# Group normalisation, eight-head self-attention and a projected shortcut over four images

A Trainium2 kernel in raw Bass, and a series of changes to it. Each change is traced through the code, then its result is given.

The kernel runs 96 chunks, each of 384 queries for one pair of heads in one image, and each chunk walks 18 key tiles of 128. The tensor engine interleaves four kinds of work: `score` accumulates into SL, `top` fills MX for a later chunk's maxima, `weigh` accumulates the weighted values in OB, and `slot` spreads the projections over the PJ banks. The scalar engine takes exponentials and upper halves, the vector engine takes maxima, the lower halves of queries and values and the final sums, GpSimd splits the exponentials into PLO, and the sync engine issues loads, transposes and stores. A prologue computes the first image's group-norm sums, transposes the weights through WB (banks of OB and MX) and projects the first block. Explicit semaphores order all of it, with counts computed from the tables `UNITS`, `PLACE`, `LEFT`, `UPPER` and `KCOUNT`.

## The inputs

The reference program's inputs, by name, type and shape:

~~~text
x: float32 [4, 512, 48, 48]
L0_conv_Wq: float32 [512, 512]
L0_conv_Wk: float32 [512, 512]
L0_conv_Wv: float32 [512, 512]
L0_conv_Wsc: float32 [512, 512]
L0_conv_gamma: float32 [1, 512, 1, 1]
~~~

## The kernel

This version passes the check below. Parts that the changes do not touch are left out, as marked.

~~~python
from contextlib import ExitStack
import concourse.bass as bass
from concourse import mybir
F32 = mybir.dt.float32
F16 = mybir.dt.float16
BF16 = mybir.dt.bfloat16
ALU = mybir.AluOpType
ACT = mybir.ActivationFunctionType
AX = mybir.AxisListType
P = 128
BATCH, C, N = 4, 512, 48 * 48
HEADS = 8
D = C // HEADS
CT = C // P
PAIRS = HEADS // 2
CH = 384
NCH = N // CH
QT = CH // P
MT = N // P
KT = N // CH
V1 = 2 * D + 1
AW = D + 1
OW = AW + 1
PB = 4
GROUP = C // 32
EPS = 1e-5
WS = 64.0
QS = 8.0
ONE = 256.0
SS = QS * QS
BLOCKS = BATCH * PAIRS
CHUNKS = BLOCKS * NCH
LAST = (BLOCKS - 1) * NCH
STEPS = CHUNKS * MT
TOPS = CHUNKS * MT
LEAD = MT + 4
LAG = 3
KH, DH, DL, QH, QL = range(5)
AHEAD = (("k", 0), ("k", 1), ("v", 0), ("k", 2), ("k", 3), ("v", 1), ("k", 4), ("k", 5), ("q", 0),
         ("v", 2), ("v", 3), ("q", 1), ("v", 4), ("v", 5), ("q", 2), ("q", 3), ("q", 4), ("q", 5))
FIRST = (("k", 0), ("k", 1), ("v", 0), ("k", 2), ("v", 1), ("k", 3), ("v", 2), ("k", 4), ("q", 0), ("k", 5))
BESIDE = (("q", 1), ("v", 3), ("v", 4), ("v", 5), ("q", 2), ("q", 3), ("q", 4), ("q", 5))
ORDER = (0, 2, 1, 3)
TURN = {w: i for i, w in enumerate(ORDER)}
BY_SCALAR = (0, 3)
STARTS = (0, 4, 9, 13)
SLOTS = (3, 3, 3, 3, 3, 2, 3, 2, 2, 3, 3, 3, 3, 3, 2, 3, 2, 2)
TERMS = 3 * CT
def block_of(k):
    b = max(i for i, at in enumerate(STARTS) if at <= k)
    lo = sum(SLOTS[STARTS[b]:k])
    return b, lo, lo + SLOTS[k]
def unit_in(J):
    if J < 0 or J >= 4 * CHUNKS:
        return None
    n, b = divmod(J, 4)
    if b == 0:
        return ("sc", n)
    if n >= LAST:
        return None
    g, c = divmod(n, NCH)
    kind, part = AHEAD[3 * c + b - 1]
    return (kind, g + 1, part)
def done_at(s):
    if s < 0:
        return None
    n, k = divmod(s, MT)
    if k + 1 != MT and k + 1 not in STARTS:
        return None
    return unit_in(4 * n + block_of(k)[0] - 1)
def root_unit(n, k):
    g, c = divmod(n, NCH)
    if k == MT - 1 and g % PAIRS == 1 and g // PAIRS + 1 < BATCH and c < 2:
        return ("r", g // PAIRS + 1, c)
    return None
def units():
    out = [(kind, 0, c) for kind, c in FIRST + BESIDE]
    out += [unit_in(J) for J in range(4 * CHUNKS) if unit_in(J)]
    out.append(("f", CHUNKS - 1))
    return out
UNITS = units()
PLACE = {u: i for i, u in enumerate(UNITS)}
LEFT = {u: i + 1 for i, u in enumerate(u for u in UNITS if u[0] != "k")}
UPPER = {u: i + 1 for i, u in enumerate(u for u in UNITS if u[0] in "qv")}
KCOUNT = {u: i + 1 for i, u in enumerate(u for u in UNITS if u[0] == "k")}
OPENING = len(FIRST) + len(BESIDE)
def build(nc, x, wq, wk, wv, wsc, gamma, out):
    ctx = ExitStack()
    with ctx:
        def sb(name, shape, dt):
            return ctx.enter_context(nc.sbuf_tensor(name, shape, dt))
        def sem(name):
            return ctx.enter_context(nc.semaphore(name))
        QK = sb("QK", [P, 2, 5, N], F16)
        V = sb("V", [P, 2, MT, 2 * V1], F16)
        X = sb("X", [P, 2, 2, CT, N], F16)
        WT = sb("WT", [P, 4, 2, CT, C], F16)
        PE32 = sb("PE32", [P, PB, 2 * CH], F32)
        PLO = sb("PLO", [P, PB, 2 * CH], F16)
        KF = sb("KF", [P, (MT + 1) * P], F32)
        DF = sb("DF", [P, 2, CH], F32)
# ... lines 102 to 107 left out
        CR = sb("CR", [P, QT, P], F16)
# ... lines 109 to 122 left out
        SL = ctx.enter_context(nc.psum_tensor("SL", [P, 2, 512], F32))
        MX = ctx.enter_context(nc.psum_tensor("MX", [P, 2, 512], F32))
        OB = ctx.enter_context(nc.psum_tensor("OB", [P, 2, 512], F32))
        PJ = ctx.enter_context(nc.psum_tensor("PJ", [P, 2, 512], F32))
        UB = (SL[:, 0, :], SL[:, 1, :], PJ[:, 0, :], PJ[:, 1, :])
# ... lines 128 to 131 left out
        WB = (OB[:, 0, :], MX[:, 0, :], MX[:, 1, :], OB[:, 1, :])
        def bank(u):
            i = PLACE[u]
            return UB[i % 4] if i < OPENING else PJ[:, (i - OPENING) % 2, :]
        def same_bank_before(u):
            i = PLACE[u]
            if i < 4:
                return None
            if i < OPENING:
                return UNITS[i - 4]
            return {PLACE[x] % 2: x for x in UNITS[OPENING - 4:OPENING] if PLACE[x] % 4 > 1}[(i - OPENING) % 2] \
                if i < OPENING + 2 else UNITS[i - 2]
        ROOTS = [(MX if b else PJ)[:, 1, CH:CH + CT] for b in range(BATCH)]
        s_const = sem("s_const")
        s_wld = [sem(f"s_wld{i}") for i in range(4)]
        s_gam = sem("s_gam")
        s_cc0 = sem("s_cc0")
        s_w = sem("s_w")
        s_wh = sem("s_wh")
        s_wf = sem("s_wf")
        s_x0 = [sem(f"s_x0{i}") for i in range(NCH)]
        s_pj = sem("s_pj")
# ... lines 154 to 160 left out
        s_dk = sem("s_dk")
        s_mx = sem("s_mx")
        s_mxf = sem("s_mxf")
        s_cc = sem("s_cc")
        s_score = sem("s_score")
        s_exp = sem("s_exp")
        s_rest = sem("s_rest")
        s_half = sem("s_half")
        s_av = sem("s_av")
        s_oe = sem("s_oe")
        s_rc = sem("s_rc")
        s_wt = sem("s_wt")
        s_ah = sem("s_ah")
        s_al = sem("s_al")
        s_at = sem("s_at")
        s_fh = sem("s_fh")
        s_restd = sem("s_restd")
        s_y = sem("s_y")
        s_fo = sem("s_fo")
# ... lines 180 to 200 left out
        def rows_of(n):
            g, c = divmod(n, NCH)
            b, j = divmod(g, PAIRS)
            return slice(b * C + j * P, b * C + (j + 1) * P), slice(c * CH, (c + 1) * CH)
        def stats_part(n, k):
            g, c = divmod(n, NCH)
            if g % PAIRS or g // PAIRS + 1 == BATCH or k not in (1, 5, 11, 15):
                return None
            return (g // PAIRS, c, (1, 5, 11, 15).index(k))
        def norm_piece(n):
            g, c = divmod(n, NCH)
            if g % PAIRS not in (1, 2) or g // PAIRS + 1 == BATCH or c < NCH // 2:
                return None
            return (g % PAIRS - 1) * (NCH // 2) + c - NCH // 2
        def norm_part(n, k, turns):
            g, c = divmod(n, NCH)
            if norm_piece(n) is None or k not in turns:
                return None
            return (g // PAIRS, norm_piece(n), turns.index(k))
        @block.sync
        def _(sp):
            def load_piece(b, p):
                rows = x[b * C:(b + 1) * C, :].rearrange("(t p) n -> p t n", p=P)
                sp.dma_start(gx[:, :, :], rows[:, :, p * CH:(p + 1) * CH]).then_inc(s_gx, 16)
            def load_x(n):
                rows, cols = rows_of(n)
                if n >= 3:
                    sp.wait_ge(s_st[n % 3], 16 * (n // 3))
                sp.dma_start(xr[:, n % 3, :], x[rows, cols]).then_inc(s_ld[n % 3], 16)
            def store(n):
                rows, cols = rows_of(n)
                sp.wait_ge(s_fo, n + 1)
                sp.dma_start(out[rows, cols], xr[:, n % 3, :]).then_inc(s_st[n % 3], 16)
            def shift_rows(n):
                sp.wait_ge(s_cc, 2 * n + 2)
                sp.dma_start_transpose(CR[:, :, :], c16[:, :, :].rearrange("p i n -> p (i n)")).then_inc(s_cr, 16)
            def results(n):
                sp.wait_ge(s_al, n + 1)
                sp.wait_ge(s_fo, n)
                sp.dma_start_transpose(back[:, :, :], half[:, :, :].rearrange("p l n -> p (l n)")).then_inc(s_at, 16)
# ... lines 241 to 280 left out
        def _(pe):
            PARTS3 = [(0, 0), (0, 1), (1, 0)]
            WEIGHT = {"k": 0, "q": 1, "sc": 3}
            def left(u):
                if u[0] != "k":
                    pe.wait_ge(s_pjd, LEFT[u])
                elif u[1]:
                    pe.wait_ge(s_df, KCOUNT[u])
                else:
                    pe.wait_ge(s_kh, KCOUNT[u])
            def project(u, lo=0, hi=6):
                kind, dst = u[0], bank(u)
                g, c = u[1], u[2]
                if lo == 0:
                    if same_bank_before(u):
                        left(same_bank_before(u))
                    pe.wait_ge(s_wf, CT * TURN[2 if kind == "v" else WEIGHT[kind]] + CT)
                    pe.wait_ge(s_gl, c + 1)
                terms = [(wp, p, t) for t in range(CT) for wp, p in PARTS3]
# ... lines 300 to 313 left out
                if hi == 6:
                    last.then_inc(s_pj, 1)
            def term(u, rows, i, a):
                kind, dst = u[0], bank(u)
# ... lines 318 to 326 left out
                return pe.matmul(dst[:, 0:CH], WT[rows, WEIGHT[kind], wp, t, j * P:(j + 1) * P],
                                 X[rows, b % 2, p, t, c * CH:(c + 1) * CH], **edge)
            def slot(J, i):
                begun, ended = unit_in(J), unit_in(J - 1)
                if begun and i == 0:
                    left(same_bank_before(begun))
                    if begun[0] == "k" and begun[1] % PAIRS == 0:
                        pe.wait_ge(s_gno, NCH * (begun[1] // PAIRS))
                if ended and i == 0:
                    pe.wait_ge(s_low, PLACE[ended] - OPENING + 1)
                low = (QT if begun[0] == "v" else 1) if begun else 0
                high = (QT if ended[0] == "v" else 1) if ended else 0
                for a in range(QT):
                    if a < low:
                        one = term(begun, slice(0, D), i, a)
                        if i == TERMS - 1 and a == low - 1:
                            one.then_inc(s_low, 1)
                    if a < high:
                        one = term(ended, slice(D, P), i, a)
                        if i == TERMS - 1 and a == high - 1:
                            one.then_inc(s_pj, 1)
            def root(b, part, U):
                pe.wait_ge(s_gv, 3 * b + 1 + part)
                if b:
                    pe.wait_ge(s_mxf, U)
                pe.matmul(ROOTS[b], gmat[:, :], gn_var if part else mv[:, :, 0], start=True, stop=True).then_inc(s_rt, 1)
            def turn(n):
                u = ("f", n)
                left(same_bank_before(u))
                pe.wait_ge(s_wt, n + 1)
                for i in range(QT):
                    last = pe.transpose(bank(u)[:, i * P:(i + 1) * P], attn[:, i * P:(i + 1) * P], identf[:, :])
                last.then_inc(s_pj, 1)
            def top(U):
                n, k = divmod(U, MT)
                g, c = divmod(n, NCH)
                i, t = divmod(k, KT)
                if k == 0:
                    pe.wait_ge(s_upper, UPPER["q", g, c])
                    pe.wait_ge(s_kh, KCOUNT["k", g, NCH - 1])
                if U:
                    pe.wait_ge(s_mxf, U)
                if U >= LEAD and root_unit(*divmod(U - LEAD - 1, MT)):
                    b, part = root_unit(*divmod(U - LEAD - 1, MT))[1:]
                    pe.wait_ge(s_rtf, 2 * b + part + 1)
                for h in range(2):
                    r = slice(h * D, (h + 1) * D)
                    last = pe.matmul(MX[:, h, 0:CH], QK[r, g % 2, QH, c * CH + i * P:c * CH + (i + 1) * P],
                                     QK[r, g % 2, KH, t * CH:(t + 1) * CH], start=True, stop=True)
                last.then_inc(s_mx, 1)
            def score(n, k):
                g, c = divmod(n, NCH)
                s = n * MT + k
                if s:
                    pe.wait_ge(s_exp, s)
                else:
                    for u in UNITS[OPENING - 4:OPENING]:
                        if PLACE[u] % 4 < 2:
                            left(u)
                if k == 0:
                    pe.wait_ge(s_cr, 16 * (n + 1))
                    pe.wait_ge(s_dk, KCOUNT["k", g, NCH - 1])
                q = slice(c * CH, (c + 1) * CH)
                keys = slice(k * P, (k + 1) * P)
                if k == 0:
                    for h in range(2):
                        r = slice(h * D, (h + 1) * D)
                        pe.matmul(SL[:, h, 0:CH], ones[r, :], CR[r, :, :], start=True, stop=False,
                                  skip_group_check=True)
                for a, b in ((DH, QH), (DL, QH), (DH, QL)):
                    for h in range(2):
                        r = slice(h * D, (h + 1) * D)
                        last = pe.matmul(SL[:, h, 0:CH], QK[r, g % 2, a, keys], QK[r, g % 2, b, q],
                                         start=False, stop=a == DH and b == QL, skip_group_check=True)
                last.then_inc(s_score, 1)
            def weigh(s, part):
                n, k = divmod(s, MT)
                g = n // NCH
                if part == 0:
                    if k == 0:
                        if n:
                            pe.wait_ge(s_oe, n)
                        left(("v", g, NCH - 1))
                    if s + 1 < STEPS:
                        pe.wait_ge(s_rest, s + 1)
                    else:
                        pe.wait_ge(s_restd, 1)
                else:
                    pe.wait_ge(s_half, s + 1)
                cross = (s + part) % 2
                for i in range(QT):
                    for piece in range(3):
                        for half_rows in range(2):
                            r = slice(half_rows * D, (half_rows + 1) * D)
                            h = half_rows ^ cross
                            p0 = h * CH + i * P
                            acc = OB[:, h, i * OW:i * OW + AW]
                            v = V[r, g % 2, k, h * V1:(h + 1) * V1]
                            begin = k == 0 and part == 0 and i == 0 and piece == 0
                            end = k == MT - 1 and part == 1 and i == QT - 1 and piece == 2
                            upper = PE32[r, s % PB, p0:p0 + P].bitcast(BF16)[:, 1:2 * P:2]
                            if piece == 0:
                                last = pe.matmul(acc, upper, v[:, D:V1], start=begin, stop=False,
                                                 skip_group_check=True)
                            elif piece == 1:
                                last = pe.matmul(acc[:, 0:D], upper, v[:, 0:D], start=False, stop=False,
                                                 skip_group_check=True)
                            else:
                                last = pe.matmul(acc, PLO[r, s % PB, p0:p0 + P], v[:, D:V1], start=False,
                                                 stop=end, skip_group_check=True)
                last.then_inc(s_half if part == 0 else s_av, 1)
            pe.wait_ge(s_const, 3)
            def weights(w, part=range(CT)):
                pe.wait_ge(s_wld[w], 16)
                for t in part:
                    n = TURN[w] * CT + t
                    if n >= 4:
                        pe.wait_ge(s_wf, n - 3)
                    for o in range(CT):
                        last = pe.transpose(WB[n % 4][:, o * P:(o + 1) * P], wnat[:, w, o, t * P:(t + 1) * P],
                                            identf[:, :])
                    last.then_inc(s_w, 1)
            root(0, 0, 0)
            weights(0, (0, 1))
# ... lines 451 to 466 left out
                top(2 * i + 1)
                if u:
                    project(u, 3, 6)
            for n in range(CHUNKS):
                for k in range(MT):
                    s = n * MT + k
                    U = s + LEAD
                    b, lo, hi = block_of(k)
                    score(n, k)
                    if s >= LAG:
                        weigh(s - LAG, 0)
                    if U < TOPS:
                        top(U)
                    if s >= LAG and (lo == 0 or k == 2):
                        weigh(s - LAG, 1)
                    for i in range(lo, hi):
                        slot(4 * n + b, i)
                    if s >= LAG and not (lo == 0 or k == 2):
                        weigh(s - LAG, 1)
# ... lines 486 to 492 left out
        def _(act):
            def keys_diff_upper(u):
                g, c = u[1], u[2]
                act.wait_ge(s_df, KCOUNT[u])
                act.activation(QK[:, g % 2, DH, c * CH:(c + 1) * CH], DF[:, KCOUNT[u] % 2, :], ACT.Copy).then_inc(s_dh, 1)
            def leave(u):
                kind = u[0]
                if kind not in "kqv":
                    return
                g, c = u[1], u[2]
                src = bank(u)[:, 0:CH]
                act.wait_ge(s_pj, PLACE[u] + 1)
                if kind == "k":
                    act.activation(KF[:, P + c * CH:P + (c + 1) * CH], src, ACT.Copy,
                                   scale=QS / WS).then_inc(s_kf, 1)
                    if g == 0:
                        act.activation(QK[:, 0, KH, c * CH:(c + 1) * CH], src, ACT.Copy,
                                       scale=QS / WS).then_inc(s_kh, 1)
                if kind == "q":
                    act.activation(QK[:, g % 2, QH, c * CH:(c + 1) * CH], src, ACT.Copy,
                                   scale=QS / WS).then_inc(s_upper, 1)
                if kind == "v":
                    vv = V[:, g % 2, c * QT:(c + 1) * QT, :].rearrange("p a (h x) -> p a h x", x=V1)
                    act.activation(vv[:, :, :, D:2 * D], src.rearrange("p (a h d) -> p a h d", a=QT, h=2),
                                   ACT.Copy, scale=QS / WS).then_inc(s_upper, 1)
            def keys_upper(u):
                g, c = u[1], u[2]
                act.wait_ge(s_kf, KCOUNT[u])
                act.activation(QK[:, g % 2, KH, c * CH:(c + 1) * CH], KF[:, P + c * CH:P + (c + 1) * CH],
                               ACT.Copy).then_inc(s_kh, 1)
            def exps(s):
                act.wait_ge(s_score, s + 1)
                if s >= PB:
                    act.wait_ge(s_av, s - PB + 1)
                act.activation(PE32[:, s % PB, :].rearrange("p (h n) -> p h n", h=2), SL[:, :, 0:CH],
                               ACT.Exp, scale=1.0 / SS).then_inc(s_exp, 1)
            def evacuate(n):
                act.wait_ge(s_av, (n + 1) * MT)
                if n:
                    act.wait_ge(s_wt, n)
                act.activation(Oe[:, :, :, :], OB[:, :, 0:QT * OW].rearrange(
                    "p h (i x) -> p h i x", x=OW)[:, :, :, 0:AW], ACT.Copy).then_inc(s_oe, 1)
            def divide(n, i):
                if i == 0:
                    act.wait_ge(s_rc, n + 1)
                    act.wait_ge(s_al, n)
                for h in range(2):
                    one = act.activation(attn[:, i * P + h * D:i * P + (h + 1) * D], Oe[:, h, i, 0:D],
                                         ACT.Copy, scale=rc[:, h, i, :])
                if i == QT - 1:
                    one.then_inc(s_wt, 1)
            def result_upper(n):
                act.wait_ge(s_wt, n + 1)
                if n:
                    act.wait_ge(s_at, 16 * n)
                act.activation(half[:, 0, :], attn[:, :], ACT.Copy).then_inc(s_ah, 1)
            def weights(w, part=range(CT)):
                for t in part:
                    act.wait_ge(s_w, TURN[w] * CT + t + 1)
                    act.activation(WT[:, w, 0, t, :], WB[t][:, :], ACT.Copy, scale=WS).then_inc(s_wh, 1)
            def scale(c):
                act.wait_ge(s_rstd, 1)
                for t in range(CT):
                    one = act.activation(first[:, c, t, :], first[:, c, t, :], ACT.Identity,
                                         bias=gn_bias[:, t:t + 1], scale=gn_rstd[:, t:t + 1])
                one.then_inc(s_gt, 1)
            def upper(c):
                if c in BY_SCALAR:
                    act.wait_ge(s_gt, BY_SCALAR.index(c) + 1)
                else:
                    act.wait_ge(s_gd, sum(1 for x in range(c) if x not in BY_SCALAR) + 1)
                act.activation(X[:, 0, 0, :, c * CH:(c + 1) * CH], first[:, c, :, :], ACT.Copy).then_inc(s_gh, 1)
            act.wait_ge(s_const, 1)
            act.activation(DF[:, 0, 0:P], identf[:, :], ACT.Sqrt)
            weights(0, (0,))
            act.wait_ge(s_gv, 3)
            act.activation(gn_root, gn_ve, ACT.Sqrt).then_inc(s_gs, 1)
            weights(0, (1, 2, 3))
            scale(0)
# ... lines 572 to 596 left out
            for n in range(CHUNKS):
                for k in range(MT):
# ... lines 599 to 612 left out
                    if k == 0 and n and root_unit(n - 1, MT - 1) and root_unit(n - 1, MT - 1)[2] == 1:
                        b = root_unit(n - 1, MT - 1)[1]
                        act.wait_ge(s_gv, 3 * b + 3)
                        act.activation(gn_root, gn_ve, ACT.Sqrt).then_inc(s_gs, 1)
                    if norm_part(n, k, (8, 10, 13, 15)):
                        b, c, t = norm_part(n, k, (8, 10, 13, 15))
# ... lines 619 to 623 left out
                    if norm_part(n, k, (9, 11, 14, 16)):
                        b, c, t = norm_part(n, k, (9, 11, 14, 16))
                        act.wait_ge(s_gt, len(BY_SCALAR) + CT * (NCH * b + c) + t + 1)
                        act.activation(X[:, (b + 1) % 2, 0, t, c * CH:(c + 1) * CH], gx[:, t, :],
                                       ACT.Copy).then_inc(s_gh, 1)
            evacuate(CHUNKS - 1)
        @block.vector
        def _(dve):
            def leave(u):
                kind = u[0]
                src = bank(u)[:, 0:CH]
                if kind == "k" and u[1]:
                    c = u[2]
                    dve.wait_ge(s_kf, KCOUNT[u])
                    dve.wait_ge(s_dk, KCOUNT[u] - 2)
                    nc.vector.scalar_tensor_tensor(
                        out=DF[:, KCOUNT[u] % 2, :], in0=src, scalar=QS / WS, in1=KF[:, c * CH:(c + 1) * CH],
                        op0=ALU.mult, op1=ALU.subtract).then_inc(s_df, 1)
                if kind == "q":
                    g, c = u[1], u[2]
                    dve.wait_ge(s_upper, UPPER[u])
                    nc.vector.scalar_tensor_tensor(
                        out=QK[:, g % 2, QL, c * CH:(c + 1) * CH], in0=src, scalar=QS / WS,
                        in1=QK[:, g % 2, QH, c * CH:(c + 1) * CH], op0=ALU.mult, op1=ALU.subtract
                        ).then_inc(s_pjd, 1)
                if kind == "v":
                    g, c = u[1], u[2]
                    dve.wait_ge(s_upper, UPPER[u])
                    vv = V[:, g % 2, c * QT:(c + 1) * QT, :].rearrange("p a (h x) -> p a h x", x=V1)
                    nc.vector.scalar_tensor_tensor(
                        out=vv[:, :, :, 0:D], in0=src.rearrange("p (a h d) -> p a h d", a=QT, h=2),
                        scalar=QS / WS, in1=vv[:, :, :, D:2 * D], op0=ALU.mult, op1=ALU.subtract
                        ).then_inc(s_pjd, 1)
                if kind == "sc":
                    n = u[1]
                    dve.wait_ge(s_ld[n % 3], 16 * (n // 3 + 1))
                    dve.wait_ge(s_pj, PLACE[u] + 1)
                    nc.vector.scalar_tensor_tensor(
                        out=xr[:, n % 3, :], in0=src, scalar=1.0 / WS, in1=xr[:, n % 3, :],
                        op0=ALU.mult, op1=ALU.add).then_inc(s_pjd, 1)
                if kind == "f":
                    n = u[1]
                    dve.wait_ge(s_pjd, LEFT["sc", n])
                    dve.wait_ge(s_pj, PLACE[u] + 1)
                    nc.vector.scalar_tensor_tensor(
                        out=xr[:, n % 3, :], in0=src, scalar=gam[:, PAIRS - 1:PAIRS], in1=xr[:, n % 3, :],
                        op0=ALU.mult, op1=ALU.add).then_inc(s_fo, 1)
            def add_result(n, l):
                j = n // NCH % PAIRS
                if l == 0:
                    dve.wait_ge(s_pjd, LEFT["sc", n])
                    dve.wait_ge(s_at, 16 * (n + 1))
                else:
                    dve.wait_ge(s_fh, n + 1)
                nc.vector.scalar_tensor_tensor(
                    out=xr[:, n % 3, :], in0=back[:, l * QT:(l + 1) * QT, :].rearrange("p i n -> p (i n)"),
                    scalar=gam[:, j:j + 1], in1=xr[:, n % 3, :],
                    op0=ALU.mult, op1=ALU.add).then_inc(s_fo if l else s_fh, 1)
            def top(U):
                n, k = divmod(U, MT)
                dve.wait_ge(s_mx, U + 1)
                nc.vector.tensor_reduce(mx3[:, n % 2, :, k], MX[:, :, 0:CH], AX.X, ALU.max).then_inc(s_mxf, 1)
            def shift_parts(n):
                dve.wait_ge(s_mxf, (n + 1) * MT)
                nc.vector.tensor_reduce(cmx[:, :, :], mx3[:, n % 2, :, :].rearrange("p h (i t) -> p h i t", t=KT),
                                        AX.X, ALU.max).then_inc(s_cc, 1)
                dve.wait_ge(s_cc, 2 * n + 1)
                nc.vector.tensor_scalar(c16[:, :, 0:D + 1:D], cmx[:, :, :].rearrange("p h i -> p i h"), -1.0 / ONE,
                                        None, ALU.mult).then_inc(s_cc, 1)
            def invert(n):
                dve.wait_ge(s_oe, n + 1)
                if n:
                    dve.wait_ge(s_wt, n)
                nc.vector.reciprocal(rc[:, :, :, :], Oe[:, :, :, D:AW]).then_inc(s_rc, 1)
            def aggregate():
                for t in range(CT):
                    last = nc.vector.bn_aggr(mv[:, t, :], stat[:, t, :])
                last.then_inc(s_gv, 1)
            steps = [0]
            def link(ins):
                steps[0] = steps[0] + 1
                ins.then_inc(s_gn, 1)
                dve.wait_ge(s_gn, steps[0])
            def root_mean(b):
                dve.wait_ge(s_rt, 2 * b + 1)
                nc.vector.tensor_copy(gn_mean, ROOTS[b]).then_inc(s_rtf, 1)
                dve.wait_ge(s_rtf, 2 * b + 1)
                dve.sem_inc(s_gm, 1)
            def root_var(b):
                dve.wait_ge(s_rt, 2 * b + 2)
                nc.vector.tensor_scalar(gn_ve, ROOTS[b], EPS, None, ALU.add).then_inc(s_gv, 1)
                dve.wait_ge(s_gv, 3 * b + 3)
                dve.sem_inc(s_rtf, 1)
            def root_invert(b):
                dve.wait_ge(s_gs, b + 1)
                nc.vector.reciprocal(gn_r, gn_root).then_inc(s_gr, 1)
            def divide(n):
                dve.wait_ge(s_rc, n + 1)
                dve.wait_ge(s_al, n)
                nc.vector.tensor_tensor(
                    attn[:, :].rearrange("p (i h d) -> p h i d", h=2, d=D), Oe[:, :, :, 0:D],
                    rc[:, :, :, :].to_broadcast([P, 2, QT, D]), ALU.mult).then_inc(s_wt, 1)
            def weights(w):
                for t in range(CT):
                    dve.wait_ge(s_wh, TURN[w] * CT + t + 1)
                    nc.vector.scalar_tensor_tensor(
                        out=WT[:, w, 1, t, :], in0=WB[t][:, :], scalar=WS, in1=WT[:, w, 0, t, :],
                        op0=ALU.mult, op1=ALU.subtract).then_inc(s_wf, 1)
            def scale(c):
                for t in range(CT):
                    last = nc.vector.tensor_scalar(
                        first[:, c, t, :], first[:, c, t, :], gn_mean[:, t:t + 1],
                        gn_rstd[:, t:t + 1], ALU.subtract, ALU.mult)
                last.then_inc(s_gd, 1)
            def lower(c):
                dve.wait_ge(s_gh, c + 1)
                nc.vector.tensor_tensor(X[:, 0, 1, :, c * CH:(c + 1) * CH], first[:, c, :, :],
                                        X[:, 0, 0, :, c * CH:(c + 1) * CH], ALU.subtract).then_inc(s_gl, 1)
            nc.vector.memset(gn[:, :, :], 0.0).then_inc(s_gn0, 1)
            for c in range(NCH):
                dve.wait_ge(s_x0[c], 16)
                for t in range(CT):
                    last = nc.vector.bn_stats(stat[:, t, c * 6:c * 6 + 6], first[:, c, t, :])
                last.then_inc(s_gst, 1)
            dve.wait_ge(s_gn0, 1)
            dve.wait_ge(s_gst, NCH)
# ... lines 750 to 753 left out
            link(nc.vector.tensor_tensor(gn_sq, gn_dev, gn_dev, ALU.mult))
            nc.vector.tensor_tensor(gn_var, gn_sq, mv[:, :, 1], ALU.add).then_inc(s_gv, 1)
            root_var(0)
            root_invert(0)
# ... lines 758 to 762 left out
            link(nc.vector.tensor_tensor(gn_b, gn_mean, gn_rstd, ALU.mult))
            nc.vector.tensor_scalar(gn_bias, gn_b, -1.0, None, ALU.mult).then_inc(s_rstd, 1)
            dve.wait_ge(s_rstd, 1)
            weights(0)
# ... lines 767 to 783 left out
            dve.wait_ge(s_gam, 16 * PAIRS)
            nc.vector.tensor_scalar(gam[:, :], gam[:, :], 1.0 / QS, None, ALU.mult).then_inc(s_gam, 1)
            dve.wait_ge(s_gam, 16 * PAIRS + 1)
            for i in range(LEAD // 2):
# ... lines 788 to 790 left out
                top(2 * i + 1)
                if 2 * i + 2 == MT:
                    dve.wait_ge(s_const, 7)
                    shift_parts(0)
            for n in range(CHUNKS):
                for k in range(MT):
                    s = n * MT + k
                    U = s + LEAD
                    if k == LAG and n:
                        invert(n - 1)
                    if U < TOPS:
                        top(U)
                    if k == 4 and n and root_unit(n - 1, MT - 1) and root_unit(n - 1, MT - 1)[2] == 1:
                        root_invert(root_unit(n - 1, MT - 1)[1])
                    if done_at(s):
                        leave(done_at(s))
                    if stats_part(n, k):
                        b, p, t = stats_part(n, k)
                        if t == 0:
                            dve.wait_ge(s_gx, 16 * (2 * NCH * b + p + 1))
                        one = nc.vector.bn_stats(stat[:, t, p * 6:p * 6 + 6], gx[:, t, :])
                        if t == CT - 1:
# ... lines 813 to 823 left out
                            root_mean(b)
                        else:
                            root_var(b)
            dve.wait_ge(s_exp, STEPS)
            nc.vector.tensor_tensor(PLO[:, (STEPS - 1) % PB, :], PE32[:, (STEPS - 1) % PB, :],
                                    PE32[:, (STEPS - 1) % PB, :].bitcast(BF16)[:, 1:4 * CH:2],
                                    ALU.subtract).then_inc(s_restd, 1)
            add_result(CHUNKS - 2, 0)
            add_result(CHUNKS - 2, 1)
            invert(CHUNKS - 1)
            divide(CHUNKS - 1)
            leave(("f", CHUNKS - 1))
        @block.gpsimd
        def _(pool):
            def keys_diff(u):
                c = u[2]
                pool.wait_ge(s_kf, KCOUNT[u])
                if KCOUNT[u] > 1:
                    pool.wait_ge(s_dk, KCOUNT[u] - 1)
                nc.gpsimd.tensor_tensor(DF[:, KCOUNT[u] % 2, :], KF[:, P + c * CH:P + (c + 1) * CH],
                                        KF[:, c * CH:(c + 1) * CH], ALU.subtract).then_inc(s_df, 1)
            def keys_diff_lower(u):
                g, c = u[1], u[2]
                pool.wait_ge(s_dh, KCOUNT[u])
                nc.gpsimd.tensor_tensor(QK[:, g % 2, DL, c * CH:(c + 1) * CH], DF[:, KCOUNT[u] % 2, :],
                                        QK[:, g % 2, DH, c * CH:(c + 1) * CH], ALU.subtract).then_inc(s_dk, 1)
            def result_lower(n):
                pool.wait_ge(s_ah, n + 1)
                nc.gpsimd.tensor_tensor(half[:, 1, :], attn[:, :], half[:, 0, :], ALU.subtract).then_inc(s_al, 1)
            def split(s):
                pool.wait_ge(s_exp, s + 1)
                nc.gpsimd.tensor_tensor(PLO[:, s % PB, :], PE32[:, s % PB, :],
                                        PE32[:, s % PB, :].bitcast(BF16)[:, 1:4 * CH:2],
                                        ALU.subtract).then_inc(s_rest, 1)
            links = [0]
            def link(ins):
                links[0] = links[0] + 1
                ins.then_inc(s_gp, 1)
                pool.wait_ge(s_gp, links[0])
            def root_var(b):
                pool.wait_ge(s_gm, b + 1)
                link(nc.gpsimd.tensor_tensor(gn_dev, mv[:, :, 0], gn_mean, ALU.subtract))
                link(nc.gpsimd.tensor_tensor(gn_sq, gn_dev, gn_dev, ALU.mult))
                nc.gpsimd.tensor_tensor(gn_var, gn_sq, mv[:, :, 1], ALU.add).then_inc(s_gv, 1)
            def root_scale(b):
                pool.wait_ge(s_gr, b + 1)
                link(nc.gpsimd.tensor_tensor(gn_a, gn_r, gn_r, ALU.mult))
                link(nc.gpsimd.tensor_tensor(gn_b, gn_a, gn_ve, ALU.mult))
                link(nc.gpsimd.tensor_scalar(gn_a, gn_b, -0.5, 1.5, ALU.mult, ALU.add))
                link(nc.gpsimd.tensor_tensor(gn_rstd, gn_r, gn_a, ALU.mult))
                link(nc.gpsimd.tensor_tensor(gn_b, gn_mean, gn_rstd, ALU.mult))
                nc.gpsimd.tensor_scalar(gn_bias, gn_b, -1.0, None, ALU.mult).then_inc(s_rstd, 1)
            nc.gpsimd.memset(identf[:, :], 0.0).then_inc(s_cc0, 1)
            nc.gpsimd.memset(identh[:, :], 0.0).then_inc(s_cc0, 1)
            nc.gpsimd.memset(gmat[:, :], 1.0 / GROUP).then_inc(s_cc0, 1)
            pool.wait_ge(s_cc0, 3)
            for mat in (identf, identh):
                nc.gpsimd.affine_select(out=mat[:, :], in_=mat[:, :], compare_op=ALU.not_equal, fill=1.0,
                                        base=0, pattern=[[-1, P]], channel_multiplier=1).then_inc(s_const, 1)
            gm = gmat[:, :].rearrange("p (g i) -> p g i", i=GROUP)
            nc.gpsimd.affine_select(out=gm, in_=gm, compare_op=ALU.is_ge, fill=0.0, base=0,
                                    pattern=[[-GROUP, P // GROUP], [0, GROUP]], channel_multiplier=1
                                    ).then_inc(s_cc0, 1)
            pool.wait_ge(s_cc0, 4)
            nc.gpsimd.affine_select(out=gm, in_=gm, compare_op=ALU.is_ge, fill=0.0, base=GROUP - 1,
                                    pattern=[[GROUP, P // GROUP], [0, GROUP]], channel_multiplier=-1
                                    ).then_inc(s_const, 1)
            nc.gpsimd.memset(V[:, :, :, :].rearrange("p b a (h x) -> p (b a h) x", x=V1)[:, :, 2 * D:V1],
                             1.0).then_inc(s_const, 1)
            nc.gpsimd.memset(KF[:, 0:P], 0.0).then_inc(s_const, 1)
            nc.gpsimd.memset(Oe[:, :, :, :], 0.0).then_inc(s_const, 1)
            nc.gpsimd.memset(c16[:, :, :], 0.0).then_inc(s_const, 1)
            nc.gpsimd.memset(ones[:, :], ONE).then_inc(s_const, 1)
            pool.wait_ge(s_const, 8)
            pool.wait_ge(s_mx, 1)
            for c in range(NCH):
                keys_diff(("k", 0, c))
                keys_diff_lower(("k", 0, c))
            for n in range(CHUNKS):
                for k in range(MT):
# ... lines 904 to 913 left out
                    if norm_part(n, k, (10, 12, 15, 17)):
                        b, c, t = norm_part(n, k, (10, 12, 15, 17))
                        pool.wait_ge(s_gh, NCH + CT * (NCH * b + c) + t + 1)
                        one = nc.gpsimd.tensor_tensor(
                            X[:, (b + 1) % 2, 1, t, c * CH:(c + 1) * CH], gx[:, t, :],
# ... lines 919 to 923 left out
def kernel(x, L0_conv_Wq, L0_conv_Wk, L0_conv_Wv, L0_conv_Wsc, L0_conv_gamma):
# ... lines 925 to 936 left out
    args = [nc.dram_tensor(k, a.shape, F32, kind="ExternalInput").ap() for k, a in arrays.items()]
    out = nc.dram_tensor("out", (BATCH * C, N), F32, kind="ExternalOutput").ap()
# ... lines 939 to 942 left out
~~~

## The check

Each version is built for the chip and then run in the instruction-level simulator with its race detector on. The run must end, and the outputs must be finite and agree with the reference within bounds. A version can fail by a data race (a PSUM bank conflict among them), a semaphore race, a deadlock, NaN or inf, wrong values, a read of memory that it has not written, or a refusal by the build. The simulator fills memory that was never written with NaN and refuses most reads of bytes that still belong to an earlier tile.

## Change 1, to the kernel above

~~~diff
--- before.py
+++ after.py
@@ -141,7 +141,7 @@
                 return UNITS[i - 4]
             return {PLACE[x] % 2: x for x in UNITS[OPENING - 4:OPENING] if PLACE[x] % 4 > 1}[(i - OPENING) % 2] \
                 if i < OPENING + 2 else UNITS[i - 2]
-        ROOTS = [(MX if b else PJ)[:, 1, CH:CH + CT] for b in range(BATCH)]
+        ROOT = MX[:, 1, CH:CH + CT]
         s_const = sem("s_const")
         s_wld = [sem(f"s_wld{i}") for i in range(4)]
         s_gam = sem("s_gam")
@@ -349,7 +349,8 @@
                 pe.wait_ge(s_gv, 3 * b + 1 + part)
                 if b:
                     pe.wait_ge(s_mxf, U)
-                pe.matmul(ROOTS[b], gmat[:, :], gn_var if part else mv[:, :, 0], start=True, stop=True).then_inc(s_rt, 1)
+                pe.matmul(ROOT, gmat[:, :], gn_var if part else mv[:, :, 0], start=True, stop=True).then_inc(s_rt, 1)
+                pe.wait_ge(s_rt, 2 * b + part + 1)
             def turn(n):
                 u = ("f", n)
                 left(same_bank_before(u))
@@ -366,9 +367,6 @@
                     pe.wait_ge(s_kh, KCOUNT["k", g, NCH - 1])
                 if U:
                     pe.wait_ge(s_mxf, U)
-                if U >= LEAD and root_unit(*divmod(U - LEAD - 1, MT)):
-                    b, part = root_unit(*divmod(U - LEAD - 1, MT))[1:]
-                    pe.wait_ge(s_rtf, 2 * b + part + 1)
                 for h in range(2):
                     r = slice(h * D, (h + 1) * D)
                     last = pe.matmul(MX[:, h, 0:CH], QK[r, g % 2, QH, c * CH + i * P:c * CH + (i + 1) * P],
@@ -706,12 +704,12 @@
                 dve.wait_ge(s_gn, steps[0])
             def root_mean(b):
                 dve.wait_ge(s_rt, 2 * b + 1)
-                nc.vector.tensor_copy(gn_mean, ROOTS[b]).then_inc(s_rtf, 1)
+                nc.vector.tensor_copy(gn_mean, ROOT).then_inc(s_rtf, 1)
                 dve.wait_ge(s_rtf, 2 * b + 1)
                 dve.sem_inc(s_gm, 1)
             def root_var(b):
                 dve.wait_ge(s_rt, 2 * b + 2)
-                nc.vector.tensor_scalar(gn_ve, ROOTS[b], EPS, None, ALU.add).then_inc(s_gv, 1)
+                nc.vector.tensor_scalar(gn_ve, ROOT, EPS, None, ALU.add).then_inc(s_gv, 1)
                 dve.wait_ge(s_gv, 3 * b + 3)
                 dve.sem_inc(s_rtf, 1)
             def root_invert(b):
~~~

The change puts the group-norm root sums of every batch in one place, MX[:, 1, CH:CH + CT], adds a wait on s_rt after the matmul in root, and drops top's wait on s_rtf. Two things are to be checked: whether root_mean and root_var finish reading ROOT before top writes MX again, and whether batch 0's sums are read before the weights transposes write WB[2].

The added `pe.wait_ge(s_rt, 2 * b + part + 1)` waits for the root matmul's own increment, so it can be met before the vector engine has read ROOT. For batch 1, `root_unit` names n = 6, k = 17, step 125. There the vector queue holds top(147), which raises s_mxf to 148, ahead of root_mean(1). The tensor engine's top(148) waits for that 148, so it may write MX during the read. This place is open, but from step 125 on.

Batch 0 comes earlier, in the prologue. ROOT lies in the bank of WB[2], `MX[:, 1, :]`. root's second matmul waits for s_gv at 2; root_var(0)'s read raises it to 3. In `weights`, w = 0 and t = 2 give n = 2, so `if n >= 4` skips s_wf and s_wld[0] remains.

Transposes issued before that matmul would lose columns 384:388, since the scalar engine waits for s_gv at 3 before `weights(0, (1, 2, 3))`. Issued after it, they write the bank with no order against root_var(0)'s read, and PSUM does not arbitrate.

Verdict: it fails with a data race.

Result: the version failed with a data race.

~~~text
PsumBankConflict: PSUM bank conflict (core 0): PE WRITE(MX) and the earlier DVE READ(MX) both use PSUM bank 3, partitions 0-31, and nothing orders them: the earlier instruction is DVE instruction #34 and engine PE is only synchronized with DVE instructions through #33. Two engines may not access one 2048-byte PSUM bank within the same 32-partition quadrant at the same time, reads included and whether or not their bytes overlap (here partitions 0-127 on DVE and 0-127 on PE): the bank is one single-ported RAM per partition and the hardware does not arbitrate. On trn2 the NEFF runs to completion and NRT reports TRAINIUM_NC_ERROR_TYPE_PSUM_COLLISION (NRT_EXEC_COMPLETED_WITH_ERR, code 1004), a colliding read can return corrupted data and a colliding Activation or DVE write is mostly dropped; measured for every pairing of a PE write, an Activation read or write and a DVE read or write in one block, clean across quadrants and across banks. Order the two with a semaphore wait, or put them on different banks. (neuron-cc's scheduler fences such pairs, in a pass concourse does not run; Tile serializes the accesses to each PSUM bank.)
[cut]
~~~

## Change 2, to the kernel above

~~~diff
--- before.py
+++ after.py
@@ -20,7 +20,7 @@
 KT = N // CH
 V1 = 2 * D + 1
 AW = D + 1
-OW = AW + 1
+OW = V1 + 1
 PB = 4
 GROUP = C // 32
 EPS = 1e-5
~~~

The change widens OW, the column pitch between the query blocks in OB, from AW + 1 to V1 + 1. Two things are to be checked: whether QT blocks of OW columns stay within the 512 columns of one OB bank, and whether evacuate takes from OB only columns that weigh has written.

`OW` becomes 129 + 1 = 130. In `weigh`, `acc = OB[:, h, i * OW:i * OW + AW]` puts blocks 0, 1 and 2 at columns 0:65, 130:195 and 260:325. The view in `evacuate`, `OB[:, :, 0:QT * OW]`, ends at column 390. An OB bank has 512 columns, so three blocks and the view both stay in one bank.

`evacuate` keeps `[:, :, :, 0:AW]`, which is columns i * 130 to i * 130 + 64. Pieces 0 and 2 write all 65 of these and piece 1 the first 64; columns 65:130 of a block are not taken. Piece 0 of block 0 at k = 0 carries `start=begin`, once for each bank h. The Trainium skill's PSUM page says such a matmul clears the written-bits of the whole bank in its quadrants, so the first writes of blocks 1 and 2, on disjoint columns, overwrite old sums.

`act.wait_ge(s_av, (n + 1) * MT)` holds the copy until all 18 steps are in, and `pe.wait_ge(s_oe, n)` holds the next chunk until it is done.

Verdict: it passes the check.

Result: the version passed the check.

## Change 3, on top of change 2

~~~diff
--- before.py
+++ after.py
@@ -167,6 +167,7 @@
         s_rest = sem("s_rest")
         s_half = sem("s_half")
         s_av = sem("s_av")
+        s_ou = sem("s_ou")
         s_oe = sem("s_oe")
         s_rc = sem("s_rc")
         s_wt = sem("s_wt")
@@ -415,25 +416,21 @@
                     pe.wait_ge(s_half, s + 1)
                 cross = (s + part) % 2
                 for i in range(QT):
-                    for piece in range(3):
+                    for lower in range(2):
                         for half_rows in range(2):
                             r = slice(half_rows * D, (half_rows + 1) * D)
                             h = half_rows ^ cross
                             p0 = h * CH + i * P
-                            acc = OB[:, h, i * OW:i * OW + AW]
+                            acc = OB[:, h, i * OW:i * OW + V1]
                             v = V[r, g % 2, k, h * V1:(h + 1) * V1]
-                            begin = k == 0 and part == 0 and i == 0 and piece == 0
-                            end = k == MT - 1 and part == 1 and i == QT - 1 and piece == 2
+                            begin = k == 0 and part == 0 and i == 0 and lower == 0
+                            end = k == MT - 1 and part == 1 and i == QT - 1 and lower == 1
                             upper = PE32[r, s % PB, p0:p0 + P].bitcast(BF16)[:, 1:2 * P:2]
-                            if piece == 0:
-                                last = pe.matmul(acc, upper, v[:, D:V1], start=begin, stop=False,
-                                                 skip_group_check=True)
-                            elif piece == 1:
-                                last = pe.matmul(acc[:, 0:D], upper, v[:, 0:D], start=False, stop=False,
-                                                 skip_group_check=True)
+                            if lower:
+                                last = pe.matmul(acc[:, 0:AW], PLO[r, s % PB, p0:p0 + P], v[:, 0:AW], start=False,
+                                                 stop=end, skip_group_check=True)
                             else:
-                                last = pe.matmul(acc, PLO[r, s % PB, p0:p0 + P], v[:, D:V1], start=False,
-                                                 stop=end, skip_group_check=True)
+                                last = pe.matmul(acc, upper, v, start=begin, stop=False, skip_group_check=True)
                 last.then_inc(s_half if part == 0 else s_av, 1)
             pe.wait_ge(s_const, 3)
             def weights(w, part=range(CT)):
@@ -513,7 +510,7 @@
                                    scale=QS / WS).then_inc(s_upper, 1)
                 if kind == "v":
                     vv = V[:, g % 2, c * QT:(c + 1) * QT, :].rearrange("p a (h x) -> p a h x", x=V1)
-                    act.activation(vv[:, :, :, D:2 * D], src.rearrange("p (a h d) -> p a h d", a=QT, h=2),
+                    act.activation(vv[:, :, :, 0:D], src.rearrange("p (a h d) -> p a h d", a=QT, h=2),
                                    ACT.Copy, scale=QS / WS).then_inc(s_upper, 1)
             def keys_upper(u):
                 g, c = u[1], u[2]
@@ -531,7 +528,7 @@
                 if n:
                     act.wait_ge(s_wt, n)
                 act.activation(Oe[:, :, :, :], OB[:, :, 0:QT * OW].rearrange(
-                    "p h (i x) -> p h i x", x=OW)[:, :, :, 0:AW], ACT.Copy).then_inc(s_oe, 1)
+                    "p h (i x) -> p h i x", x=OW)[:, :, :, 0:AW], ACT.Copy).then_inc(s_ou, 1)
             def divide(n, i):
                 if i == 0:
                     act.wait_ge(s_rc, n + 1)
@@ -651,8 +648,8 @@
                     dve.wait_ge(s_upper, UPPER[u])
                     vv = V[:, g % 2, c * QT:(c + 1) * QT, :].rearrange("p a (h x) -> p a h x", x=V1)
                     nc.vector.scalar_tensor_tensor(
-                        out=vv[:, :, :, 0:D], in0=src.rearrange("p (a h d) -> p a h d", a=QT, h=2),
-                        scalar=QS / WS, in1=vv[:, :, :, D:2 * D], op0=ALU.mult, op1=ALU.subtract
+                        out=vv[:, :, :, AW:V1], in0=src.rearrange("p (a h d) -> p a h d", a=QT, h=2),
+                        scalar=QS / WS, in1=vv[:, :, :, 0:D], op0=ALU.mult, op1=ALU.subtract
                         ).then_inc(s_pjd, 1)
                 if kind == "sc":
                     n = u[1]
@@ -690,8 +687,12 @@
                 dve.wait_ge(s_cc, 2 * n + 1)
                 nc.vector.tensor_scalar(c16[:, :, 0:D + 1:D], cmx[:, :, :].rearrange("p h i -> p i h"), -1.0 / ONE,
                                         None, ALU.mult).then_inc(s_cc, 1)
+            def evacuate_lower(n):
+                dve.wait_ge(s_ou, n + 1)
+                nc.vector.tensor_tensor(Oe[:, :, :, 0:D], OB[:, :, 0:QT * OW].rearrange(
+                    "p h (i x) -> p h i x", x=OW)[:, :, :, AW:V1], Oe[:, :, :, 0:D], ALU.add).then_inc(s_oe, 1)
             def invert(n):
-                dve.wait_ge(s_oe, n + 1)
+                dve.wait_ge(s_ou, n + 1)
                 if n:
                     dve.wait_ge(s_wt, n)
                 nc.vector.reciprocal(rc[:, :, :, :], Oe[:, :, :, D:AW]).then_inc(s_rc, 1)
@@ -718,6 +719,7 @@
                 dve.wait_ge(s_gs, b + 1)
                 nc.vector.reciprocal(gn_r, gn_root).then_inc(s_gr, 1)
             def divide(n):
+                dve.wait_ge(s_oe, n + 1)
                 dve.wait_ge(s_rc, n + 1)
                 dve.wait_ge(s_al, n)
                 nc.vector.tensor_tensor(
@@ -797,9 +799,11 @@
                     s = n * MT + k
                     U = s + LEAD
                     if k == LAG and n:
-                        invert(n - 1)
+                        evacuate_lower(n - 1)
                     if U < TOPS:
                         top(U)
+                    if k == LAG and n:
+                        invert(n - 1)
                     if k == 4 and n and root_unit(n - 1, MT - 1) and root_unit(n - 1, MT - 1)[2] == 1:
                         root_invert(root_unit(n - 1, MT - 1)[1])
                     if done_at(s):
@@ -830,6 +834,7 @@
                                     ALU.subtract).then_inc(s_restd, 1)
             add_result(CHUNKS - 2, 0)
             add_result(CHUNKS - 2, 1)
+            evacuate_lower(CHUNKS - 1)
             invert(CHUNKS - 1)
             divide(CHUNKS - 1)
             leave(("f", CHUNKS - 1))
@@ -888,7 +893,7 @@
             nc.gpsimd.affine_select(out=gm, in_=gm, compare_op=ALU.is_ge, fill=0.0, base=GROUP - 1,
                                     pattern=[[GROUP, P // GROUP], [0, GROUP]], channel_multiplier=-1
                                     ).then_inc(s_const, 1)
-            nc.gpsimd.memset(V[:, :, :, :].rearrange("p b a (h x) -> p (b a h) x", x=V1)[:, :, 2 * D:V1],
+            nc.gpsimd.memset(V[:, :, :, :].rearrange("p b a (h x) -> p (b a h) x", x=V1)[:, :, D:AW],
                              1.0).then_inc(s_const, 1)
             nc.gpsimd.memset(KF[:, 0:P], 0.0).then_inc(s_const, 1)
             nc.gpsimd.memset(Oe[:, :, :, :], 0.0).then_inc(s_const, 1)
~~~

The change reorders V's columns, lets one matmul multiply the upper weights by all V1 columns, and adds evacuate_lower to sum the two parts into Oe. Two things are to be checked: whether the scalar engine's divide, waiting on s_rc, reads Oe only after evacuate_lower has written it, and whether evacuate_lower ahead of top(U) closes no cycle of waits through s_ou, s_oe and s_av.

The vector queue holds evacuate_lower(n - 1), then top(U) while U < TOPS, then invert(n - 1). evacuate_lower waits for s_ou and adds OB's AW:V1 into Oe's 0:D; invert reads Oe's column D, written by the scalar engine, and raises s_rc. VectorE's queue is strict FIFO into one pipeline, as the Trainium skill's PSUM and VectorE pages state, and increments fire on completion. So s_rc stands behind the sum. Where a top stands between them, its s_mx comes from the tensor engine's top(18n + 25), issued after the wait for s_oe at n, so the sum is complete before invert(n - 1) starts. The vector engine's own `divide` also waits for s_oe.

In chunk n, evacuate_lower(n - 1) at k = 3 needs s_ou at n, hence s_av at 18n from weigh(18n - 1, 1), issued at k = 2. Ahead of that weigh, top(18n + 24) needs the vector reduction of k = 1. At k = 3 weigh(18n, 0) needs s_oe at n before top(18n + 25) is issued; evacuate_lower stands before the vector engine's top(18n + 25), so it never waits for that one. No circle closes, and s_oe covers both OB reads.

Blocks end at column 389. Upper values at 0:D, ones at D:AW and lower values at AW:V1 agree among all writers and `weigh`.

Verdict: it passes the check.

Result: the version passed the check.

## Change 4, on top of change 3

~~~diff
--- before.py
+++ after.py
@@ -470,6 +470,15 @@
                     U = s + LEAD
                     b, lo, hi = block_of(k)
                     score(n, k)
+                    if k == LAG:
+                        if U < TOPS:
+                            top(U)
+                        slot(4 * n + b, lo)
+                        slot(4 * n + b, lo + 1)
+                        weigh(s - LAG, 0)
+                        slot(4 * n + b, lo + 2)
+                        weigh(s - LAG, 1)
+                        continue
                     if s >= LAG:
                         weigh(s - LAG, 0)
                     if U < TOPS:
@@ -648,8 +657,8 @@
                     dve.wait_ge(s_upper, UPPER[u])
                     vv = V[:, g % 2, c * QT:(c + 1) * QT, :].rearrange("p a (h x) -> p a h x", x=V1)
                     nc.vector.scalar_tensor_tensor(
-                        out=vv[:, :, :, AW:V1], in0=src.rearrange("p (a h d) -> p a h d", a=QT, h=2),
-                        scalar=QS / WS, in1=vv[:, :, :, 0:D], op0=ALU.mult, op1=ALU.subtract
+                        out=vv[:, :, :, 0:D], in0=src.rearrange("p (a h d) -> p a h d", a=QT, h=2),
+                        scalar=QS / WS, in1=vv[:, :, :, D:2 * D], op0=ALU.mult, op1=ALU.subtract
                         ).then_inc(s_pjd, 1)
                 if kind == "sc":
                     n = u[1]
~~~

The change gives the tensor engine a separate order of top, slot and weigh at k == LAG, and alters the V columns that the vector engine's leave reads and writes. Two things are to be checked: whether the k == LAG branch issues everything the skipped loop body would, without a cycle of waits, and whether leave's columns match those that the scalar engine, the memset and weigh use.

At k = 3, `block_of` gives b = 0, lo = 9, hi = 12, so the branch's three slots are 9, 10 and 11. Both weigh parts and top are there, and `root_unit` is None unless k is 17. top(18n + 25) needs s_mxf at 18n + 25, raised by the vector engine at k = 2; weigh(18n, 0) needs s_oe, raised by evacuate_lower before the vector engine's own top. This place holds.

The scalar engine writes the upper part to 0:D, and GpSimd's memset writes ones to D:AW, column 64. `leave` now reads D:2 * D, columns 64 to 127, so it reads the ones column. Its wait, s_upper at 1 for ("v", 0, 0), leads back through s_pj to `pe.wait_ge(s_const, 3)`, while the V memset is the fourth s_const increment. Projecting ("q", 0, 0) needs s_pjd at 2, so this `leave` precedes the vector engine's first top, and with it `dve.wait_ge(s_const, 7)`. The read of V races the memset.

`leave` also overwrites the upper part, and columns 65 to 128 have no writer left, so it reads 65 to 127, which nothing has written.

Verdict: it fails with a data race.

Result: the version failed with a data race.

~~~text
RaceCondition: Single-core race (core 0)
READ(V) without proper synchronization with prior op WRITE(V) which is Pool instruction #13, but this READ is only synchronized with Pool instructions through #12.
Prior Instruction I-92166 :  PL Memset out=[dt.float16@V_set+64:[[9288, 128], [129, 72]]] mode=Const constant=15360  update:S[s_const]++1
Current Instruction I-86244 : DVE TensorScalarPtr wait:S[s_upper]>=1 out=[dt.float16@V_set:[[9288, 128], [129, 6], [1, 64]]] in=[dt.float32@PJ_set:[[1024, 128], [1, 384]], 0.125, dt.float16@V_set+64:[[9288, 128], [129, 6], [1, 64]]] op0=AluOpType.mult reverse0=False op1=AluOpType.subtract reverse1=False apply_transpose=False is_tensor_scalar_addr=False is_scalar_tensor_tensor=True is_tensor_tensor_scan=False negate_second_output=False  update:S[s_pjd]++1
~~~

## Change 5, to the kernel above

~~~diff
--- before.py
+++ after.py
@@ -651,8 +651,8 @@
                     dve.wait_ge(s_upper, UPPER[u])
                     vv = V[:, g % 2, c * QT:(c + 1) * QT, :].rearrange("p a (h x) -> p a h x", x=V1)
                     nc.vector.scalar_tensor_tensor(
-                        out=vv[:, :, :, 0:D], in0=src.rearrange("p (a h d) -> p a h d", a=QT, h=2),
-                        scalar=QS / WS, in1=vv[:, :, :, D:2 * D], op0=ALU.mult, op1=ALU.subtract
+                        out=vv[:, :, :, AW:V1], in0=src.rearrange("p (a h d) -> p a h d", a=QT, h=2),
+                        scalar=QS / WS, in1=vv[:, :, :, 0:D], op0=ALU.mult, op1=ALU.subtract
                         ).then_inc(s_pjd, 1)
                 if kind == "sc":
                     n = u[1]
~~~

The change makes the vector engine's leave write the lower part of V to columns AW:V1 and subtract columns 0:D instead of D:2 * D. Two things are to be checked: whether columns 0:D hold the upper part when s_upper is reached, and whether the write fills the columns that weigh reads as the lower part while preserving the upper part and the ones.

The scalar engine's `leave` writes the upper part with `vv[:, :, :, D:2 * D]`, columns 64 to 127, and then raises s_upper. Columns 0:D were the vector engine's own output columns, so at s_upper they do not hold the upper part. The subtraction takes columns that nothing has written, which the simulator fills with NaN.

`weigh` reads `v[:, 0:D]` as the lower part and `v[:, D:V1]` as upper part and ones. The new write to AW:V1 covers columns 65 to 128: it misses 0:D, overwrites 63 upper columns, and covers column 128, where GpSimd's memset of `2 * D:V1` puts the ones. For ("v", 0, 0) the wait is s_upper at 1, which leads back through s_pj to `pe.wait_ge(s_const, 3)`; the V memset raises s_const to 4. Projecting ("q", 0, 0) needs s_pjd at 2, so this `leave` precedes the vector engine's first top and therefore `dve.wait_ge(s_const, 7)`.

Two engines thus write column 128 of V unordered. That is met at the access itself.

Verdict: it fails with a data race.

Result: the version failed with a data race.

~~~text
RaceCondition: Single-core race (core 0)
WRITE(V) without proper synchronization with prior op WRITE(V) which is Pool instruction #13, but this WRITE is only synchronized with Pool instructions through #12.
Prior Instruction I-112709 :  PL Memset out=[dt.float16@V_set+128:[[9288, 128], [129, 72]]] mode=Const constant=15360  update:S[s_const]++1
Current Instruction I-106980 : DVE TensorScalarPtr wait:S[s_upper]>=1 out=[dt.float16@V_set+65:[[9288, 128], [129, 6], [1, 64]]] in=[dt.float32@PJ_set:[[1024, 128], [1, 384]], 0.125, dt.float16@V_set:[[9288, 128], [129, 6], [1, 64]]] op0=AluOpType.mult reverse0=False op1=AluOpType.subtract reverse1=False apply_transpose=False is_tensor_scalar_addr=False is_scalar_tensor_tensor=True is_tensor_tensor_scan=False negate_second_output=False  update:S[s_pjd]++1
~~~
